# A change to a kernel

A Trainium2 kernel in raw Bass for eight cores. Each change is traced through the code before it is run; then its result is given, and at the end why.

## The inputs

The reference program's inputs, by name, type and shape, before any split over the cores:

~~~text
x: float32 [2, 256, 512]
ctx_4096: float32 [2, 512, 512]
L0_xattn_x1_scale: float32 [1]
L0_xattn_x1_zp: float32 [1]
L0_xattn_x2_scale: float32 [1]
L0_xattn_x2_zp: float32 [1]
L0_ffn_gate_w: float32 [1376, 512]
L0_ffn_up_w: float32 [1376, 512]
L0_ffn_down_w: float32 [512, 1376]
L0_ffn_gate_scale: float32 []
L0_ffn_up_scale: float32 []
L0_ffn_down_scale: float32 []
L1_xattn_Wq: float32 [512, 4096]
L1_xattn_Wk: float32 [512, 512]
L1_xattn_Wv: float32 [512, 512]
L1_xattn_Wo: float32 [4096, 512]
L1_ffn_gate_w: float32 [512, 8]
L1_ffn_expert_w: float32 [8, 512, 512]
L2_xattn_Wq: float32 [512, 4096]
L2_xattn_Wk: float32 [512, 1024]
L2_xattn_Wv: float32 [512, 1024]
L2_xattn_Wo: float32 [4096, 512]
L2_xattn_q_norm_w: float32 [128]
L2_xattn_k_norm_w: float32 [128]
L2_ffn_w1: int32 [5504, 64]
L2_ffn_s1: float32 [11008]
L2_ffn_w2: int32 [5504, 64]
L2_ffn_s2: float32 [11008]
L2_ffn_w3: int32 [5504, 64]
L2_ffn_s3: float32 [11008]
L3_xattn_Wq: float32 [512, 512]
L3_xattn_bq: float32 [512]
L3_xattn_Wk: float32 [512, 512]
L3_xattn_bk: float32 [512]
L3_ffn_router_weight: float32 [64, 512]
L3_ffn_router_bias: float32 [64]
L3_ffn_expert_bias: float32 [64, 512]
~~~

## The kernel

This version passes the check below. Parts that the changes do not touch are left out, as marked.

~~~python
from collections import Counter
from contextlib import ExitStack
import concourse.bass as bass
from concourse import mybir
F32 = mybir.dt.float32
F32R = mybir.dt.float32r
BF16 = mybir.dt.bfloat16
I32 = mybir.dt.int32
ALU = mybir.AluOpType
ACT = mybir.ActivationFunctionType
AX = mybir.AxisListType
CORES = 8
P = 128
B, SQ, D = 2, 256, 512
SC = 512
QUARTERS = CORES // B
OWN = SQ // QUARTERS
KT = D // P
TT = SQ // P
CT = SC // P
KV = SC + SQ
# ... lines 22 to 24 left out
KV_HEADS = {2: 4, 4: 8}
# ... lines 26 to 41 left out
def nibble_of(kind, column):
    return int((kind * HALF + column * INTER) % (2 * GROUP) >= GROUP)
def classes(kind, nibble):
    r = [x for x in range(4) if nibble_of(kind, x) == nibble]
    return slice(r[0], r[1] + 1, r[1] - r[0])
# ... lines 47 to 53 stand in the diff
    return [("DM", n, i) for i in range(parts_of(n))]
def chunk_width(n):
    return 3 * D if CHUNKS[n][0] == "w2" else SLOT
def slot_of(load):
# ... lines 58 to 60 left out
def width_of(load):
    return {"w_dn": D, "w_gu": SLOT // 2}.get(array_of(load), SLOT)
def piece(step):
    _, load, i, n = step
    size = width_of(load) // n
    share = POOL_SHARE.get(array_of(load), 0.625)
    return i * size, i * size + int(size * share), i * size + size
def lo_parts(step):
    lo, mid, hi = piece(step)
    return int(mid > lo) + int(mid < hi)
def split(load, n=1):
    return [(k, load, i, n) for i in range(n) for k in ("HI", "LO")]
# ... lines 73 to 75 left out
def adds(step):
# ... lines 77 to 85 left out
    if k == "DM":
        return {"dq": 1}
# ... lines 88 to 94 left out
        return {"g_full": 1, "g_done": 1, "k_sq": 1, "k_ln": 1, "k_r": 1}
    if k == "QT":
        return {"g_full": 1, "g_done": 1, "hi": 1, "q_sq": 1}
    if k == "QN":
# ... lines 99 to 104 stand in the diff
        return {"t_full": 1, "t_done": 1, "hi": 1}
    if k in ("xqT", "xT", "ct", "rt"):
        return {"t_full": 1, "t_done": 1}
    if k == "S":
        return {"s_full": 1, "s_max": 1, "bias": 1}
    if k == "X":
        return {"exp": 1}
    if k == "R":
        return {"rinv": 1, "p_ready": 1}
    if k in ("T", "KT"):
# ... lines 115 to 128 left out
class Counts:
    def __init__(self):
        self.value = Counter(g_done=2, t_done=2)
    def at(self, sem, more=0):
        return self.value[sem] + more
    def any(self, sem, more=0):
        return self.value[sem] + more > 0
    def even(self, sem, more=0):
        return (self.value[sem] + more) % 2
    def passed(self, step):
        self.value.update(adds(step))
def followed(block, jobs):
    out = []
    for tt in range(tiles_of(block)):
        out += [*jobs[tt], ("bn", block, tt)]
    return out + [("xn", block, tt) for tt in range(tiles_of(block))]
# ... lines 145 to 166 left out
def attention1_steps():
    units = 8 * GROUPS
    per_kv = units // KV_HEADS[2]
    def brought(load, n):
# ... lines 171 to 207 left out
def experts_steps():
    loads = [("AB"[e % 2], "w_ex", e) for e in range(EXPERTS)] + [("A", "w_v4", 0)]
    keys = ("C", "w_k4", 0)
    out = [("begin",), *turned(3), *[("gate", tt) for tt in range(TT)], *split(loads[1])]
    for e in range(EXPERTS - 1):
        out += [("W", loads[n]) for n in (e + 3,) if n < len(loads)]
        out += [("E", e, tt) for tt in range(TT)] + split(loads[e + 2])
        out += [*([("W", keys)] if e == 0 else []), *(split(keys, 4)[2 * e - 2:2 * e] if e else [])]
    return out + followed(4, [[("E", EXPERTS - 1, tt)] for tt in range(TT)])
def attention2_steps():
    n_kv = KV_HEADS[4]
    half = n_kv // 2
    def queries(g):
# ... lines 221 to 229 stand in the diff
        return [(k, g)] if g < n_kv else []
    def fill(g):
        if g >= half:
            return []
        return [("KN", m, 1) for m in range(2 * g + 2, 2 * g + 4)] if g < 2 else [("V", m, 1) for m in range(3 * g - 6, 3 * g - 3)]
    def scores(g):
        return [[[(k, u)] if g < n_kv else [] for k in "SXR"] for u in (2 * g, 2 * g + 1)]
    second_k = ("C", "w_k4", 1)
    (s0, x0, r0), (s1, x1, r1) = scores(0)
    out = [("begin",), ("KN", 0, 0), ("W", queries(0)), ("KN", 1, 0), *turned(4),
           ("KN", 2, 0), ("KN", 3, 0), *[("V", m, 0) for m in range(CT)], *[("KN", m, 0) for m in range(CT, KVT)],
           ("W", queries(1)), ("W", second_k), ("KT", 0), ("V", CT, 0), *split(second_k, 2), ("W", ("C", "w_v4", 1)), ("QT", 0), ("W", ("B", "w_o4", 0)),
           ("V", CT + 1, 0), ("W", queries(2)),
           ("QN", 0), *s0, *s1, *x0, *r0, *x1, *r1,
           ("KN", 0, 1), ("KT", 1), ("KN", 1, 1), ("QT", 1), ("W", queries(3))]
    second = split(("C", "w_v4", 1), 2)
# ... lines 246 to 271 stand in the diff
    return [start_steps(), ffn_steps(), attention1_steps(), experts_steps(), attention2_steps(), ffn2_steps(),
            cross_steps(), router_steps()][:blocks]
def build_program(nc, ins, out, blocks=8):
    ctx = ExitStack()
    with ctx:
        sems = {}
        def sem(name):
            if name not in sems:
                sems[name] = ctx.enter_context(nc.semaphore(name))
            return sems[name]
        def sb(scope, name, shape, dt=F32):
            return scope.enter_context(nc.sbuf_tensor(name, shape, dt))
        def pair(scope, name, shape):
            return (sb(scope, name + "_hi", shape, F32R), sb(scope, name + "_lo", shape, F32R))
        X = sb(ctx, "X", [P, TT, D])
        H = pair(ctx, "H", [P, KT, KV])
        raw = {s: sb(ctx, "raw_" + s, [P, SLOT]) for s in "AB"}
        w = {"B": pair(ctx, "w_B", [P, SLOT])}
        ident = sb(ctx, "ident", [P, P])
        both = sb(ctx, "both", [P, P])
        ones = sb(ctx, "ones", [P, 2])
        ones_bf = sb(ctx, "ones_bf", [P, P], BF16)
        neg_half = sb(ctx, "neg_half", [P, 8])
        small = sb(ctx, "small", [P, 7])
        moments = sb(ctx, "moments", [P, TT, 6])
        mean_var = sb(ctx, "mean_var", [P, TT, 2])
        var = sb(ctx, "var", [P, TT])
# ... lines 299 to 304 stand in the diff
        nbias = sb(ctx, "nbias", [P, 4])
        rsum = sb(ctx, "rsum", [P, 4])
        rinv = sb(ctx, "rinv", [P, 4])
        with ExitStack() as scope:
            for s in "AC":
# ... lines 310 to 318 stand in the diff
            xn = sb(scope, "xn", [P, TT, D])
            ctx_raw = sb(scope, "ctx_raw", [P, CT, D])
            ctxT_raw = sb(scope, "ctxT_raw", [P, KT, SC])
            ctx_q = sb(scope, "ctx_q", [P, CT, D], BF16)
# ... lines 323 to 333 left out
        with ExitStack() as scope:
# ... lines 335 to 338 left out
            KX = [pair(scope, f"KX{i}", [P, KV]) for i in range(2)]
# ... lines 340 to 354 left out
        with ExitStack() as scope:
# ... lines 356 to 362 left out
            KX4 = pair(scope, "KX4", [P, KV])
            OX4 = sb(scope, "OX4", [P, 4, 2 * OWN], F32R)
            QX4 = pair(scope, "QX4", [P, OWN4])
            prob4 = [sb(scope, f"prob4{i}", [P, KV]) for i in range(2)]
# ... lines 367 to 370 left out
            rq = [sb(scope, f"rq{i}", [P, 2]) for i in range(2)]
        with ExitStack() as scope:
            sb(scope, "under_ffn2", [P, 5 * SLOT + TT * D - D])
            dq6 = sb(scope, "dq6", [P, 3 * D])
# ... lines 375 to 390 stand in the diff
            XR = sb(scope, "XR", [P, KT * P])
            r_raw = sb(scope, "r_raw", [P, KT, ROUTED])
            r_bias = sb(scope, "r_bias", [P, ROUTED])
            eb_raw = sb(scope, "eb_raw", [ROUTED, D])
            r_log = sb(scope, "r_log", [P, ROUTED])
            r_exp = sb(scope, "r_exp", [P, ROUTED])
            r_sc = sb(scope, "r_sc", [P, ROUTED])
            r_left = sb(scope, "r_left", [P, ROUTED])
            r_dense = sb(scope, "r_dense", [P, ROUTED])
# ... lines 400 to 406 stand in the diff
        S = [flat[:, 1024 * i:1024 * i + KV] for i in range(2)]
        Y = [banks[:, i, :] for i in range(4)]
# ... lines 409 to 414 stand in the diff
        def latents_all(h, tt):
            return h[:, :, SC + tt * P:SC + tt * P + P]
        def f32(ap):
            return ap.bitcast(F32)
        def hi_half(stacked):
            return stacked[:, :, 0:OWN]
        def lo_half(stacked):
            return stacked[:, :, OWN:2 * OWN]
        def both_halves(ap):
            return ap.rearrange("p k (s n) -> p k s n", s=2)
        def two_copies(ap):
            return ap.unsqueeze(1).to_broadcast([P, 2, OWN])
# ... lines 427 to 447 left out
        block = ctx.enter_context(nc.Block())
        @block.sync
        def _(sp):
            c = Counts()
            def do(step, block):
                k = step[0]
                if k == "start":
                    sp.dma_start(small[:, :], ins["small"]).then_inc(sem("dma_small"), 16)
                    sp.dma_start(X[:, :, :], ins["x"].rearrange("(t p) d -> p t d", p=P)).then_inc(sem("dma_x"), 16)
                    sp.dma_start(ctx_raw[:, :, :], ins["ctx"].rearrange("(t p) d -> p t d", p=P)).then_inc(sem("dma_ctx"), 16)
                elif k == "context":
                    sp.dma_start(ctxT_raw[:, :, :], ins["ctxT"]).then_inc(sem("dma_ctxT"), 16)
                    sp.dma_start(gate_raw[:, :, :], ins["gate_w"]).then_inc(sem("dma_gate"), 16)
# ... lines 461 to 467 stand in the diff
                    if c.any("lo_" + slot):
                        sp.wait_ge(sem("lo_" + slot), c.at("lo_" + slot))
                    n = width_of(step[1])
                    sp.dma_start(raw[slot][:, 0:n], ins[dram][i]).then_inc(sem("dma_" + slot), 16)
                elif k in ("PK", "SC"):
                    n = step[1]
                    which, ch = CHUNKS[n]
                    if n < (BUFFERS if k == "PK" else 2):
                        sp.wait_ge(sem("g_full"), c.at("g_full"))
                        sp.wait_ge(sem("t_full"), c.at("t_full"))
                    elif k == "PK":
                        sp.wait_ge(sem("nib"), c.at("nib"))
                    else:
                        sp.wait_ge(sem("dq"), c.at("dq"))
                    if k == "PK":
                        m = 3 * D if which == "w2" else SLOT // 2
                        sp.dma_start(pk[n % BUFFERS][:, 0:m], ins["packed_" + which][ch]).then_inc(sem(f"dma_pk{n % BUFFERS}"), 16)
# ... lines 485 to 493 stand in the diff
            walk(c, do)
            sp.wait_ge(sem("g_done"), c.at("g_done"))
            sp.dma_start(out, X[0:OWN, 0, :]).then_inc(sem("dma_out"), 16)
            sp.wait_ge(sem("dma_out"), 16)
        @block.tensor
        def _(pe):
# ... lines 500 to 510 left out
            keys_turned, turned_at, heads_out, dequantised, landed = {}, {}, {}, {}, {}
            def over(pair_, f):
                return tuple(f(t) for t in pair_)
            def bank_g():
                pe.wait_ge(sem("g_done"), c.at("g_done", -1))
                return G[c.even("g_full")]
# ... lines 517 to 519 left out
            def weights(slot):
                pe.wait_ge(sem("lo_" + slot), c.at("lo_" + slot))
                return w[slot]
            def do(step, block):
# ... lines 524 to 533 left out
                elif k == "sums":
                    for kt in range(CT):
                        pe.wait_ge(sem("cq"), kt + 1)
# ... lines 537 to 549 left out
                    m.then_inc(sem("g_full"), 1)
                elif k == "GU":
                    i = step[1]
                    w_ = weights("AB"[i % 2])
# ... lines 554 to 561 left out
                    m.then_inc(sem("g_full"), 1)
                elif k == "D":
                    i = step[1]
                    w_ = weights(f"dn{i % 2}")
# ... lines 566 to 573 left out
                elif k in ("V", "KN"):
                    _, m_, chunk = step
                    w_ = weights("C" if k == "KN" or chunk else "B" if block <= 2 else "A")
# ... lines 577 to 586 left out
                    m.then_inc(sem("g_full"), 1)
                elif k == "K":
                    _, g_, n = step
                    w_ = weights("C")
# ... lines 591 to 599 left out
                    m.then_inc(sem("g_full"), 1)
                elif k == "KT":
                    g_ = step[1]
                    if g_ % 4 == 0:
                        pe.wait_ge(sem("g_done"), keys_done[g_ // 4])
# ... lines 605 to 610 left out
                elif k == "q":
                    _, j, half = step
                    w_ = weights("A")
# ... lines 614 to 620 left out
                    m.then_inc(sem("g_full"), 1)
                elif k == "W":
                    landed[step[1][1:]] = c.at("dma_" + step[1][0], 16)
                elif k == "QT":
                    g_ = step[1]
                    slot = "B" if g_ == 0 else "A" if g_ % 2 else "Q"
                    pe.wait_ge(sem("dma_" + slot), landed["w_q4", g_])
# ... lines 628 to 634 left out
                    m.then_inc(sem("g_full"), 1)
# ... lines 636 to 640 left out
                    m.then_inc(sem("g_full"), 1)
                elif k == "S":
                    u = step[1]
                    if block == 2:
                        r = u % 8
                        kv = u // (8 * GROUPS // KV_HEADS[2])
                        pe.wait_ge(sem("g_done"), max(keys_done[kv], queries_done[r // 4]))
                        at = (r // 2 % 2) * SQ + (r % 2) * P
                        a = over(QX, lambda t: t[:, r // 4, at:at + P])
                        keys = KX[kv % 2]
                    else:
                        pe.wait_ge(sem("t_done"), keys_turned[0])
                        pe.wait_ge(sem("g_done"), queries_done[0])
                        a = over(QX4, lambda t: t[:, (u % 2) * P:(u % 2) * P + P])
                        keys = KX4
# ... lines 656 to 660 left out
                    m.then_inc(sem("s_full"), 1)
# ... lines 662 to 685 left out
                    m.then_inc(sem("g_full"), 1)
                elif k == "Wo" and block == 2:
                    half, tt = divmod(step[1], 2)
                    w_ = weights("B")
                    if tt == 0:
                        pe.wait_ge(sem("g_done"), heads_out[0])
                    g = bank_g()
                    for h in range(2):
                        at = (2 * half + h) * D
# ... lines 695 to 711 stand in the diff
                elif k == "gate":
                    tt = step[1]
                    if tt == 0:
                        pe.wait_ge(sem("gate_split"), 1)
                        pe.wait_ge(sem("t_done"), c.at("t_done"))
                    g = bank_g()
# ... lines 718 to 720 left out
                    m.then_inc(sem("g_full"), 1)
                elif k == "E":
                    _, e, tt = step
                    w_ = weights("AB"[e % 2])
# ... lines 725 to 728 left out
                    m.then_inc(sem("g_full"), 1)
                elif k == "DM":
                    dequantised[step[1]] = c.at("dq", 1)
                elif k == "GT":
# ... lines 733 to 737 left out
                    pe.wait_ge(sem("dq"), dequantised[2 * i + 1])
                    for tile in range(4):
                        for which in range(2):
                            for kt in range(KT):
                                m = nc.tensor.matmul(GU2[i % 2][which][:, tile * P:tile * P + P], dq[2 * i + which][:, kt * D + tile * P:kt * D + tile * P + P],
                                                     two_copies(XP[:, kt, :]), start=kt == 0, stop=kt == KT - 1)
                    m.then_inc(sem("i_full"), 1)
                elif k == "D2":
                    kind = step[1]
                    pe.wait_ge(sem("dq"), dequantised[6 + kind])
                    pe.wait_ge(sem("i_done"), max(2, (3 * kind + 2) // 4 + 1))
                    for m_ in range(3):
                        m = nc.tensor.matmul(Y[0], inT[:, 3 * kind + m_, :], dq[6 + kind][:, m_ * D:m_ * D + D],
                                             start=kind + m_ == 0, stop=kind == 3 and m_ == 2)
# ... lines 752 to 770 stand in the diff
                    pe.wait_ge(sem("g_done"), c.at("g_done"))
                    for dt in range(KT):
                        m = nc.tensor.matmul(Y[1], QC[:, dt, :], KC[:, dt, :], start=dt == 0, stop=dt == KT - 1)
                    m.then_inc(sem("c_full"), 1)
                elif k == "ct":
                    pe.wait_ge(sem("c_exp"), 1)
                    t = bank_t()
                    for m_ in range(CT):
# ... lines 779 to 789 stand in the diff
                    pe.wait_ge(sem("t_done"), c.at("t_done"))
                    g = bank_g()
                    for kt in range(KT):
                        m = nc.tensor.matmul(g[:, 0:ROUTED], XR[:, kt * P:kt * P + P], r_raw[:, kt, :], start=kt == 0, stop=kt == KT - 1)
                    m.then_inc(sem("g_full"), 1)
# ... lines 795 to 802 left out
                    nc.tensor.matmul(g, r_T[:, :], eb_raw[:, :], start=True, stop=True).then_inc(sem("g_full"), 1)
# ... lines 804 to 809 left out
        def _(act):
            c = Counts()
            copy = nc.scalar.activation
            def do(step, block):
# ... lines 814 to 816 left out
                elif k == "scale":
                    act.wait_ge(sem("derived"), 1)
                    act.wait_ge(sem("dma_ctx"), 16)
                    for kt in range(CT):
                        copy(ctx_raw[:, kt, :], ctx_raw[:, kt, :], ACT.Identity, bias=sc("z2"), scale=derived[:, 1:2])\
                            .then_inc(sem("scaled"), 1)
# ... lines 823 to 827 left out
                elif k == "context":
                    act.wait_ge(sem("dma_ctxT"), 16)
                    for kt in range(KT):
                        copy(H[0][:, kt, 0:SC], ctxT_raw[:, kt, :], ACT.Copy).then_inc(sem("ctx_hi"), 1)
                elif k == "begin":
# ... lines 833 to 838 left out
                elif k == "HI":
                    _, load, i, n = step
                    slot, (at, _, end) = slot_of(load), piece(step)
                    if c.any("g_full"):
# ... lines 843 to 848 stand in the diff
                    act.wait_ge(sem("t_full"), c.at("t_full", 1))
                    t = T[c.even("t_full")]
                    if block == 7:
                        copy(XR[:, :], t, ACT.Copy).then_inc(sem("t_done"), 1)
                    else:
                        copy((XP if block == 5 else XC)[:, :, :], t.rearrange("p (k n) -> p k n", k=KT)[:, :, 0:OWN], ACT.Copy)\
                            .then_inc(sem("t_done"), 1)
                elif k == "xnT":
                    tt = step[1]
                    act.wait_ge(sem("t_full"), c.at("t_full", 1))
                    src = T[c.even("t_full")].rearrange("p (k n) -> p k n", k=KT)
# ... lines 860 to 862 left out
                elif k == "GU":
                    i = step[1]
                    act.wait_ge(sem("g_full"), c.at("g_full", 1))
                    copy(silu[:, :], G[c.even("g_full")][:, 0:SQ], ACT.Silu, scale=sc("gate")).then_inc(sem("silu"), 1)
                    act.wait_ge(sem("g_done"), c.at("g_done", 1))
                    copy(inner[i % 2][0][:, :], gated[:, :], ACT.Copy).then_inc(sem("hi"), 1)
                elif k == "GT":
                    act.wait_ge(sem("i_full"), c.at("i_full", 1))
                    copy(silu2[step[1] % 2][:, :, :], pairs_of(GU2[step[1] % 2][0])[:, :, 0, :], ACT.Silu).then_inc(sem("silu"), 1)
                elif k == "V":
                    _, m_, chunk = step
                    act.wait_ge(sem("g_full"), c.at("g_full", 1))
                    copy(values(block, m_, chunk, 0), G[c.even("g_full")], ACT.Copy).then_inc(sem("hi"), 1)
                elif k == "K":
                    _, g_, n = step
                    lo, hi = SPAN[n]
                    act.wait_ge(sem("g_full"), c.at("g_full", 1))
                    copy(KX[g_ % 2][0][:, lo:hi], G[c.even("g_full")][:, 0:hi - lo], ACT.Copy).then_inc(sem("hi"), 1)
                elif k == "KN":
                    m_ = step[1]
                    act.wait_ge(sem("g_full"), c.at("g_full", 1))
# ... lines 884 to 892 left out
                elif k == "KT":
                    for half in range(2):
                        act.wait_ge(sem("t_full"), c.at("t_full", half + 1))
                        at = slice(3 * P * half, 3 * P * half + 3 * P)
                        copy(KX4[0][:, at], T[c.even("t_full", half)][:, 0:3 * P], ACT.Copy, scale=qk_w[:, 2:3]).then_inc(sem("hi"), 1)
                elif k == "QN":
                    act.wait_ge(sem("g_done"), c.at("g_done", 1))
# ... lines 900 to 902 left out
                elif k == "q":
                    act.wait_ge(sem("g_full"), c.at("g_full", 1))
                    copy(QX[0][:, step[2], :], G[c.even("g_full")], ACT.Copy, scale=HD ** -0.5).then_inc(sem("hi"), 1)
                elif k == "QT":
                    act.wait_ge(sem("g_full"), c.at("g_full", 1))
# ... lines 908 to 924 left out
                elif k == "PV":
                    act.wait_ge(sem("g_full"), c.at("g_full", 1))
# ... lines 927 to 929 left out
                    else:
                        copy(hi_half(OX4), g[:, 0:OWN4].rearrange("p (h n) -> p h n", n=OWN), ACT.Copy).then_inc(sem("hi"), 1)
# ... lines 932 to 940 left out
                elif k == "ct":
                    act.wait_ge(sem("t_full"), c.at("t_full", 1))
                    copy(PC[:, :], T[c.even("t_full")], ACT.Copy).then_inc(sem("t_done"), 1)
# ... lines 944 to 946 left out
                elif k == "rt":
                    act.wait_ge(sem("t_full"), c.at("t_full", 1))
                    copy(r_T[:, :], T[c.even("t_full")][0:ROUTED, 0:P], ACT.Copy).then_inc(sem("t_done"), 1)
            walk(c, do)
        @block.vector
        def _(dve):
            c = Counts()
            chained = [0]
            brought = {}
# ... lines 956 to 959 left out
            ts, tt_, stt = nc.vector.tensor_scalar, nc.vector.tensor_tensor, nc.vector.scalar_tensor_tensor
            def split_lo(dst, src, hi_, done, more=1):
                dve.wait_ge(sem("hi"), c.at("hi", more))
                tt_(dst, src, f32(hi_), ALU.subtract).then_inc(sem(done), 1)
# ... lines 964 to 966 left out
            def do(step, block):
                k = step[0]
                if k == "start":
                    dve.sem_inc(sem("g_done"), 2)
# ... lines 971 to 978 left out
                    stt(d[:, 5:6], d[:, 2:3], float(SC), d[:, 3:4], ALU.mult, ALU.mult).then_inc(sem("derived"), 1)
                    dve.wait_ge(sem("derived"), 1)
                elif k == "bn":
# ... lines 982 to 985 left out
                        dve.wait_ge(sem("g_done"), c.at("g_done"))
                    chain(nc.vector.bn_stats(moments[:, tt, :], X[:, tt, :]))
                    chain(nc.vector.bn_aggr(mean_var[:, tt, :], moments[:, tt, :]))
                    ts(var[:, tt:tt + 1], mean_var[:, tt, 1:2], 1e-5, None, ALU.add).then_inc(sem("var"), 1)
# ... lines 990 to 1005 left out
                elif k == "quantise":
                    for kt in range(CT):
                        dve.wait_ge(sem("scaled"), kt + 1)
                        rounded(ctx_q[:, kt, :], ctx_raw[:, kt, :], lambda i_: i_.then_inc(sem("cq"), 1))
# ... lines 1010 to 1027 left out
                    dve.wait_ge(sem("g_full"), c.at("g_full", 1))
                    stt(q_tmp[:, :], G[c.even("g_full")], row_bias[:, tt:tt + 1], cz[:, :], ALU.add, ALU.add)\
                        .then_inc(sem("g_done"), 1)
                    dve.wait_ge(sem("g_done"), c.at("g_done", 1))
# ... lines 1032 to 1037 left out
                        .then_inc(sem("g_done"), 1)
# ... lines 1039 to 1047 left out
                elif k == "K":
                    _, g_, n = step
# ... lines 1050 to 1055 left out
                        k_r[m_ % 2][:, :].unsqueeze(2).to_broadcast([P, 4, HD]), ALU.mult).then_inc(sem("g_done"), 1)
# ... lines 1057 to 1062 left out
                elif k == "LO":
                    slot, (_, at, end) = slot_of(step[1]), piece(step)
                    if at < end:
                        dve.wait_ge(sem("hi_" + slot), c.at("hi_" + slot))
                        tt_(w[slot][1][:, at:end], raw[slot][:, at:end], f32(w[slot][0][:, at:end]), ALU.subtract)\
                            .then_inc(sem("lo_" + slot), 1)
# ... lines 1069 to 1072 left out
                        .then_inc(sem("g_done"), 1)
# ... lines 1074 to 1076 left out
                        .then_inc(sem("g_done"), 1)
                elif k == "QN":
                    dve.wait_ge(sem("g_full"), c.at("g_full", 1))
                    ts(qvar[:, :], G[c.even("g_full")][:, 0:2], 1.0 / HD, 1e-6, ALU.mult, ALU.add).then_inc(sem("g_done"), 1)
# ... lines 1081 to 1083 left out
                elif k == "S":
                    u = step[1]
                    dve.wait_ge(sem("s_full"), c.at("s_full", 1))
                    nc.vector.reduce_max(top[:, u % 4:u % 4 + 1], S[u % 2], AX.X).then_inc(sem("s_max"), 1)
                    dve.wait_ge(sem("s_max"), c.at("s_max", 1))
# ... lines 1089 to 1097 left out
                elif k == "T":
                    u = step[1]
                    for half in range(2):
                        src = T[c.even("t_full", half)][:, 0:3 * P].rearrange("p (k n) -> p k n", k=3)
                        hi_, lo_ = (turned_probs(block, u, part, half) for part in range(2))
                        split_lo(lo_, src, hi_, "t_done", more=half + 1)
                elif k == "PV":
                    g = G[c.even("g_full")]
# ... lines 1106 to 1108 left out
                    else:
                        split_lo(lo_half(OX4), g[:, 0:OWN4].rearrange("p (h n) -> p h n", n=OWN), hi_half(OX4), "g_done")
                elif k == "Wo" and block == 2:
                    tt = step[1] % 2
# ... lines 1113 to 1130 stand in the diff
                    chain(tt_(x, Y[0].rearrange("p (r d) -> p r d", r=4), x, ALU.add))
                elif k == "gate":
                    tt = step[1]
                    dve.wait_ge(sem("g_full"), c.at("g_full", 1))
                    nc.vector.tensor_copy(padded[:, tt, 6:WIDE], G[c.even("g_full")][:, 0:EXPERTS]).then_inc(sem("g_done"), 1)
                    if tt == TT - 1:
                        dve.wait_ge(sem("g_done"), c.at("g_done", 1))
# ... lines 1138 to 1146 left out
                        chain(tt_(e_exp[:, :, :], e_exp[:, :, :], chosen[:, :, :], ALU.mult))
                        chain(nc.vector.reduce_sum(e_sum[:, :], e_exp[:, :, :], AX.X))
# ... lines 1149 to 1152 left out
                elif k == "E":
                    _, e, tt = step
                    dve.wait_ge(sem("g_full"), c.at("g_full", 1))
                    dve.wait_ge(sem("g_done"), c.at("g_done"))
                    stt(X[:, tt, :], G[c.even("g_full")], e_w[:, tt, e:e + 1], X[:, tt, :], ALU.mult, ALU.add)\
# ... lines 1158 to 1167 stand in the diff
                    dve.wait_ge(sem(f"dma_pk{n % BUFFERS}"), brought["PK", n])
                    numbers = dq[n][:, 0:chunk_width(n)].bitcast(I32)
                    for nibble, shift in enumerate((MSB, LSB)):
                        if CHUNKS[n][0] == "w2":
                            r = classes(CHUNKS[n][1], nibble)
                            src, dst = (t.rearrange("p (m r d) -> p m r d", m=3, r=4)[:, :, r, :] for t in (pk[n % BUFFERS][:, :], numbers))
                        else:
                            src = pk[n % BUFFERS][:, 0:SLOT // 2].rearrange("p (t h) -> p t h", t=2)
                            dst = numbers.rearrange("p (t b h) -> p t b h", t=2, b=2)[:, :, nibble, :]
                        i_ = ts(dst, src, *shift)
                    i_.then_inc(sem("nib"), 1)
                elif k == "DM":
                    _, n, part = step
# ... lines 1181 to 1183 left out
                    dve.wait_ge(sem(f"dma_scale{n % 2}"), brought["SC", n])
                    tt_(dq[n][:, at], dq[n][:, at].bitcast(I32), scales[n % 2][:, at], ALU.mult).then_inc(sem("dq"), 1)
# ... lines 1186 to 1188 left out
                elif k == "ck":
                    dt = step[1]
                    dve.wait_ge(sem("dma_bc"), 16)
                    dve.wait_ge(sem("g_full"), c.at("g_full", 1))
                    ts(KC[:, dt, :], G[c.even("g_full")], bias_c[:, 1, dt:dt + 1], None, ALU.add).then_inc(sem("g_done"), 1)
                elif k == "cq":
                    dve.wait_ge(sem("dma_bc"), 16)
                    dve.wait_ge(sem("g_full"), c.at("g_full", 1))
                    bias = bias_c[:, 0, :].unsqueeze(2).to_broadcast([P, KT, P])
                    tt_(QC[:, :, :], G[c.even("g_full")].rearrange("p (k n) -> p k n", n=P), bias, ALU.add).then_inc(sem("g_done"), 1)
# ... lines 1199 to 1202 left out
                elif k == "cpv":
                    dve.wait_ge(sem("c_exp"), 1)
                    chain(nc.vector.reciprocal(stat_c[:, 3:4], stat_c[:, 2:3]))
                    dve.wait_ge(sem("g_full"), c.at("g_full", 1))
                    stt(X[:, 0, :], G[c.even("g_full")], stat_c[:, 3:4], X[:, 0, :], ALU.mult, ALU.add).then_inc(sem("g_done"), 1)
                elif k == "rl":
                    dve.wait_ge(sem("dma_rb"), 16)
                    dve.wait_ge(sem("g_full"), c.at("g_full", 1))
                    tt_(r_log[:, :], G[c.even("g_full")][:, 0:ROUTED], r_bias[:, :], ALU.add).then_inc(sem("g_done"), 1)
                elif k == "choose":
                    dve.wait_ge(sem("g_done"), c.at("g_done"))
# ... lines 1214 to 1224 left out
                elif k == "rm":
                    dve.wait_ge(sem("g_full"), c.at("g_full", 1))
                    tt_(X[:, 0, :], G[c.even("g_full")], X[:, 0, :], ALU.add).then_inc(sem("g_done"), 1)
            walk(c, do)
            dve.wait_ge(sem("g_done"), c.at("g_done"))
        @block.gpsimd
        def _(pool):
# ... lines 1232 to 1236 left out
            def split(parts, src, own, done):
                hi_part(parts[0], src).then_inc(sem(own), 1)
                split_count[0] += 1
                pool.wait_ge(sem(own), split_count[0])
                lo_part(parts[1], src, parts[0]).then_inc(sem(done), 1)
            split_count = [0]
            def do(step, block):
# ... lines 1244 to 1262 left out
                elif k == "lows":
                    kt = step[1]
                    pool.wait_ge(sem("ctx_hi"), kt + 1)
                    lo_part(H[1][:, kt, 0:SC], ctxT_raw[:, kt, :], H[0][:, kt, 0:SC]).then_inc(sem("ctx_lo"), 1)
# ... lines 1267 to 1269 left out
                elif k == "LO":
                    slot, (at, end, _) = slot_of(step[1]), piece(step)
                    if at < end:
                        pool.wait_ge(sem("hi_" + slot), c.at("hi_" + slot))
                        lo_part(w[slot][1][:, at:end], raw[slot][:, at:end], w[slot][0][:, at:end]).then_inc(sem("lo_" + slot), 1)
# ... lines 1275 to 1285 left out
def kernel(**inputs):
# ... lines 1287 to 1298 left out
    both = np.stack([gate_t.reshape(KT, P, IT, P), up_t.reshape(KT, P, IT, P)])
# ... lines 1300 to 1329 left out
        "w_xq": tiled(v["L3_xattn_Wq"].T)[None], "w_xk": tiled(v["L3_xattn_Wk"].T)[None],
# ... lines 1331 to 1344 left out
        by_batch.append({"ctx": np.ascontiguousarray(c4), "ctx_rows": np.ascontiguousarray(tiled(c4)[None]),
                         "ctxT": np.ascontiguousarray(c4.T.reshape(KT, P, SC).transpose(1, 0, 2))})
    for core in range(CORES):
# ... lines 1348 to 1351 left out
    ins = {k[3:]: nc.dram_tensor(k, a.shape, _mybir.dt.from_np(a.dtype), kind="ExternalInput").ap() for k, a in in_maps[0].items()}
# ... lines 1353 to 1356 left out
~~~

## The check

Each version is built for the chip and then run in the instruction-level simulator with its race detector on. The run must end, and the outputs must be finite and agree with the reference within bounds. A version can fail by a data race, a semaphore race, a deadlock, NaN or inf, wrong values, a read of memory that it has not written, or a refusal by the build. The simulator fills memory that was never written with NaN and refuses most reads of bytes that still belong to an earlier tile.

## Change 1, to the kernel above

~~~diff
--- before.py
+++ after.py
@@ -47,7 +47,7 @@
 CHUNKS = [("w1", 0), ("w3", 0), ("w1", 1), ("w3", 1), ("w1", 2), ("w3", 2), *[("w2", k) for k in range(4)]]
 BUFFERS = 3
 SLOT = 2048
-POOL_SHARE = {"w_gu": 0.75, "w_dn": 0, "w_o4": 0.5, "w_xk": 1}
+POOL_SHARE = {"w_gu": 0.75, "w_dn": 0, "w_o4": 1, "w_xk": 1}
 def parts_of(n):
     return 3 if CHUNKS[n][0] == "w2" else 2
 def scaled(n):
@@ -99,6 +99,8 @@
         return {"g_full": 1, "g_done": 1, "q_ln": 1, "rq": 1}
     if k in ("V", "PV", "q"):
         return {"g_full": 1, "g_done": 1, "hi": 1}
+    if k == "Wo4":
+        return {"wo_full": 1}
     if k in ("Wo", "E", "gate", "qmm", "ck", "cq", "cpv", "rl", "rm", "fold4"):
         return {"g_full": 1, "g_done": 1}
     if k == "xnT":
@@ -221,9 +223,8 @@
         return ("B" if g == 0 else "A" if g % 2 else "Q", "w_q4", g)
     def of_queries(g):
         return [("W", queries(g))] if g < n_kv else []
-    last_output = ("A", "w_o4", n_kv - 1)
     def of_output(g):
-        return split(("B", "w_o4", g), 2) if g + 1 < n_kv else []
+        return split(("B", "w_o4", g), 2)
     def weights(slot, array, g):
         return [("W", (slot, array, g))] if g < n_kv else []
     def of(k, g):
@@ -246,26 +247,30 @@
     for g in range(n_kv):
         (s0, x0, r0), (s1, x1, r1) = scores(g + 1)
         b = of_output(g)
-        numbers = [("DS", g - half)] if g >= half else []
-        later = {half - 1: [("PK", 0), ("SC", 0), ("PK", 1)], half: [("SC", 1), ("PK", 2)], half + 1: [("W", last_output), ("PK", 3)],
-                 half + 2: [("PK", 4)], half + 3: [("PK", 5)]}.get(g, [])
-        mid = {half + 1: [*scaled(0), ("SC", 2)], half + 2: [*scaled(1), ("SC", 3)], half + 3: [*split(last_output, 2), *scaled(2), ("SC", 4)]}.get(g, [])
-        out += [("T", 2 * g), *of("QN", g + 1), *s0, ("T", 2 * g + 1), *s1, *x0, *x1, *r0, *r1,
-                *([("Wo", g - 1)] if g else []), *of("KT", g + 2), *b, *numbers, *of("QT", g + 2), *of_queries(g + 4), *mid,
-                *(second[2:] if g == 2 else []), ("PV", g), *later, *fill(g),
-                *(weights("B", "w_o4", g + 1) if g + 2 < n_kv else []), *(second[0:2] if g == 1 else [])]
-    return out + [("Wo", n_kv - 1), *followed(5, [[("fold4",)]])]
+        keys = split(("C", "w_xk", 0), 2)
+        more_v = {1: second[0:2], 2: [*second[2:], ("W", ("C", "w_xk", 0))]}.get(g, [])
+        brought = {half - 1: [("PK", 0), ("SC", 0), ("PK", 1), ("SC", 1), ("PK", 2)], half + 1: [("SC", 2), ("PK", 3)], half + 2: [("SC", 3), ("PK", 4)]}.get(g, [])
+        if g == n_kv - 1:
+            out += [("T", 2 * g), ("Wo4", g - 1), *b[0:2], ("T", 2 * g + 1), *b[2:], ("ck", 1), *scaled(2), ("SC", 4), ("PK", 5), ("PV", g), ("ck", 2),
+                    ("DS", 3), ("Wo4", g)]
+            continue
+        out += [("T", 2 * g), *of("QN", g + 1), *s0, ("T", 2 * g + 1), *s1, *x0, *x1, *([("DM", g - half - 1, 1)] if g > half else []), *r0, *r1,
+                *([("Wo4", g - 1)] if g else []), *of("KT", g + 2), *b, ("W", ("B", "w_o4", g + 1)), *([("DS", g - half)] if g >= half else []),
+                *of("QT", g + 2), *of_queries(g + 4), *(keys[2 * (g - half):2 * (g - half) + 2] if g >= half else []),
+                *([("DM", g - half, 0)] if half <= g < half + 2 else []), *([("ck", 0)] if g == half + 2 else []),
+                ("PV", g), *brought, *fill(g), *more_v]
+    return out + followed(5, [[("fold4",)]]) + [("ck", 3)]
 def ffn2_steps():
-    keys, queries, rows = ("B", "w_xk", 0), ("Q", "w_xq", 0), ("C", "ctx_rows", 0)
+    queries, rows = ("R", "w_xq", 0), ("Q", "ctx_rows", 0)
     def dequantised(n):
         return [("DS", n), *scaled(n)]
-    out = [("begin",), ("W", keys), ("W", queries), *scaled(3), ("SC", 5), ("PK", 6), ("xT", 5), *split(keys, 2),
-           *dequantised(4), ("SC", 6), ("PK", 7), *dequantised(5), ("SC", 7), ("PK", 8), ("GT", 0),
-           *dequantised(6), ("SC", 8), ("PK", 9), *dequantised(7), ("SC", 9), ("GT", 1), ("W", rows),
-           *dequantised(8), *dequantised(9), ("GT", 2), ("ck", 0), *[("D2", kind) for kind in range(4)]]
-    return out + followed(6, [[("fold",)]]) + [("ck", 1), ("ck", 2)]
+    out = [("begin",), *scaled(3), ("SC", 5), ("PK", 6), ("xT", 5),
+           *dequantised(4), ("SC", 6), ("PK", 7), *dequantised(5), ("SC", 7), ("PK", 8), ("GT", 0), ("W", queries), ("W", rows),
+           *dequantised(6), ("SC", 8), ("PK", 9), *dequantised(7), ("SC", 9), ("GT", 1),
+           *dequantised(8), *dequantised(9), ("GT", 2), *[("D2", kind) for kind in range(4)]]
+    return out + followed(6, [[("fold",)]])
 def cross_steps():
-    return [("begin",), ("xT", 6), ("ck", 3), ("cq",), ("cs",), ("ct",), *followed(7, [[("cpv",)]])]
+    return [("begin",), ("xT", 6), ("cq",), ("cs",), ("ct",), *followed(7, [[("cpv",)]])]
 def router_steps():
     return [("begin",), ("xT", 7), ("rl",), ("choose",), ("rx",), ("rt",), ("rm",)]
 def blocks_of_steps(blocks):
@@ -299,6 +304,7 @@
         rstd = sb(ctx, "rstd", [P, TT])
         qk_w = sb(ctx, "qk_w", [P, 3])
         eps = sb(ctx, "eps", [P, 1])
+        bias_c = sb(ctx, "bias_c", [P, 2, KT])
         gate_raw = sb(ctx, "gate_raw", [P, KT, EXPERTS])
         gate_w = pair(ctx, "gate_w", [P, KT, EXPERTS])
         top = sb(ctx, "top", [P, 4])
@@ -310,9 +316,7 @@
                 w[s] = pair(scope, "w_" + s, [P, SLOT])
         with ExitStack() as scope:
             raw["Q"] = sb(scope, "raw_Q", [P, SLOT])
-            dq4 = sb(scope, "dq4", [P, SLOT])
-            dq1 = sb(scope, "dq1", [P, SLOT])
-            dq2 = sb(scope, "dq2", [P, SLOT])
+            raw["R"] = sb(scope, "raw_R", [P, SLOT])
         with ExitStack() as scope:
             sb(scope, "under_ffn1", [P, 4 * SLOT])
             raw["C"] = sb(scope, "raw_C", [P, SLOT])
@@ -375,16 +379,15 @@
             dq7 = sb(scope, "dq7", [P, 3 * D])
             pk = [sb(scope, f"pk{i}", [P, 3 * D], I32) for i in range(BUFFERS)]
             scales = [sb(scope, f"scale{i}", [P, SLOT]) for i in range(2)]
-            dq3 = sb(scope, "dq3", [P, SLOT])
+            KC = sb(scope, "KC", [P, KT, SC])
             dq9 = sb(scope, "dq9", [P, 3 * D])
-            KC = sb(scope, "KC", [P, KT, SC])
+            dq4 = sb(scope, "dq4", [P, SLOT])
             dq5 = sb(scope, "dq5", [P, SLOT])
             inT = sb(scope, "inT", [P, HT, 2 * OWN])
             XP = sb(scope, "XP", [P, KT, OWN])
             silu2 = [sb(scope, f"silu2{i}", [P, 4, OWN]) for i in range(2)]
             XC = sb(scope, "XC", [P, KT, OWN])
             QC = sb(scope, "QC", [P, KT, P])
-            bias_c = sb(scope, "bias_c", [P, 2, KT])
             stat_c = sb(scope, "stat_c", [P, 4])
             prob_c = sb(scope, "prob_c", [P, SC])
             PC = sb(scope, "PC", [P, CT * P])
@@ -400,7 +403,7 @@
             r_top = sb(scope, "r_top", [P, 8])
             r_stat = sb(scope, "r_stat", [P, 5])
             r_T = sb(scope, "r_T", [ROUTED, P])
-            dq = [raw["C"], dq1, dq2, dq3, dq4, dq5, dq6, dq7, raw["A"], dq9]
+            dq = [raw["R"], raw["Q"], raw["A"], raw["C"], dq4, dq5, dq6, dq7, raw["B"], dq9]
         acc4 = X[:, 1, :]
         banks = ctx.enter_context(nc.psum_tensor("banks", [P, 8, 512], F32))
         flat = banks[:, :, :].rearrange("p b n -> p (b n)")
@@ -409,6 +412,7 @@
         T = [banks[:, 4 + i, :] for i in range(2)]
         G = [banks[:, 6 + i, :] for i in range(2)]
         GU2 = [[Y[2], Y[3]], [Y[0], Y[1]]]
+        WOA = banks[:, 0:4, :].rearrange("p (s b) n -> p s b n", b=2)[:, :, 1, KV - 512:]
         SPAN = {0: (0, SC), 1: (SC, KV)}
         def latents(h, kt, tt):
             return h[:, kt, SC + tt * P:SC + tt * P + P]
@@ -461,7 +465,9 @@
                     sp.dma_start(qk_w[:, 0:2], ins["qk_norm"]).then_inc(sem("dma_qk"), 16)
                 elif k == "W":
                     slot, dram, i = step[1]
-                    if slot == "C" and block in (3, 5):
+                    if block == 5:
+                        sp.wait_ge(sem("i_full"), c.at("i_full"))
+                    if slot == "C" and block == 3:
                         sp.wait_ge(sem("g_full"), c.at("g_full"))
                     if block == 4 and slot != "C":
                         sp.wait_ge(sem("g_full"), c.at("g_full"))
@@ -485,9 +491,10 @@
                     else:
                         m = 3 * D if which == "w2" else SLOT
                         sp.dma_start(scales[n % 2][:, 0:m], ins["scale_" + which][ch]).then_inc(sem(f"dma_scale{n % 2}"), 16)
+                elif k == "begin" and block == 4:
+                    sp.dma_start(bias_c[:, :, :], ins["b_cross"]).then_inc(sem("dma_bc"), 16)
                 elif k == "begin" and block == 5:
                     sp.wait_ge(sem("xn"), c.at("xn"))
-                    sp.dma_start(bias_c[:, :, :], ins["b_cross"]).then_inc(sem("dma_bc"), 16)
                     sp.dma_start(r_raw[:, :, :], ins["router_w"]).then_inc(sem("dma_r"), 16)
                     sp.dma_start(r_bias[:, :], ins["router_b"]).then_inc(sem("dma_rb"), 16)
                     sp.dma_start(eb_raw[:, :], ins["expert_b"]).then_inc(sem("dma_eb"), 16)
@@ -695,17 +702,19 @@
                         m = mm3(g, over(OX, lambda t: t[:, half, h * SQ + tt * P:h * SQ + tt * P + P]),
                                 over(w_, lambda t: t[:, at:at + D]), h == 0, h == 1)
                     m.then_inc(sem("g_full"), 1)
-                elif k == "Wo":
-                    w_ = weights("A" if step[1] == KV_HEADS[4] - 1 else "B")
+                elif k == "Wo4":
+                    g_ = step[1]
+                    w_ = weights("B")
                     pe.wait_ge(sem("g_done"), heads_out[0])
-                    g = bank_g()
-                    for h in range(4):
-                        for part in range(2):
-                            m = nc.tensor.matmul(g, OX4[:, h, :], w_[part][:, h * D:h * D + D], start=h + part == 0,
-                                                 stop=h == 3 and part == 1)
-                    m.then_inc(sem("g_full"), 1)
+                    for half in range(2):
+                        for h in range(4):
+                            for part in range(2):
+                                at = h * D + half * (D // 2)
+                                m = nc.tensor.matmul(WOA[:, half, :], OX4[:, h, :], w_[part][:, at:at + D // 2], start=g_ + h + part == 0,
+                                                     stop=g_ == KV_HEADS[4] - 1 and h == 3 and part == 1)
+                    m.then_inc(sem("wo_full"), 1)
                 elif k == "fold4":
-                    pe.wait_ge(sem("g_done"), c.at("g_done"))
+                    pe.wait_ge(sem("acc"), 1)
                     pe.wait_ge(sem("folds"), 1)
                     g = bank_g()
                     nc.tensor.matmul(g, both[:, :], acc4, start=True, stop=True).then_inc(sem("g_full"), 1)
@@ -752,19 +761,19 @@
                     m.then_inc(sem("d_full"), 1)
                 elif k == "ck":
                     dt = step[1]
-                    w_ = weights("B")
+                    w_ = weights("C")
                     g = bank_g()
                     for kt in range(KT):
                         m = mm3(g, over(w_, lambda t: t[:, kt * D + dt * P:kt * D + dt * P + P]),
                                 over(H, lambda h: h[:, kt, 0:SC]), kt == 0, kt == KT - 1)
                     m.then_inc(sem("g_full"), 1)
                 elif k == "cq":
-                    pe.wait_ge(sem("dma_Q"), 16)
+                    pe.wait_ge(sem("dma_R"), 16)
                     pe.wait_ge(sem("t_done"), c.at("t_done"))
                     g = bank_g()
                     for dt in range(KT):
                         for kt in range(KT):
-                            m = nc.tensor.matmul(g[:, dt * P:dt * P + P], raw["Q"][:, kt * D + dt * P:kt * D + dt * P + P],
+                            m = nc.tensor.matmul(g[:, dt * P:dt * P + P], raw["R"][:, kt * D + dt * P:kt * D + dt * P + P],
                                                  two_copies(XC[:, kt, :]), start=kt == 0, stop=kt == KT - 1)
                     m.then_inc(sem("g_full"), 1)
                 elif k == "cs":
@@ -779,11 +788,11 @@
                         m = nc.tensor.transpose(t[:, m_ * P:m_ * P + P], prob_c[:, m_ * P:m_ * P + P], ident[:, :])
                     m.then_inc(sem("t_full"), 1)
                 elif k == "cpv":
-                    pe.wait_ge(sem("dma_C"), c.at("dma_C"))
+                    pe.wait_ge(sem("dma_Q"), c.at("dma_Q"))
                     pe.wait_ge(sem("t_done"), c.at("t_done"))
                     g = bank_g()
                     for kt in range(CT):
-                        m = nc.tensor.matmul(g, PC[:, kt * P:kt * P + P], raw["C"][:, kt * D:kt * D + D], start=kt == 0, stop=kt == CT - 1)
+                        m = nc.tensor.matmul(g, PC[:, kt * P:kt * P + P], raw["Q"][:, kt * D:kt * D + D], start=kt == 0, stop=kt == CT - 1)
                     m.then_inc(sem("g_full"), 1)
                 elif k == "rl":
                     pe.wait_ge(sem("dma_r"), 16)
@@ -843,6 +852,8 @@
                         act.wait_ge(sem("g_full"), c.at("g_full"))
                     if c.any("d_full"):
                         act.wait_ge(sem("d_full"), c.at("d_full"))
+                    if c.any("wo_full"):
+                        act.wait_ge(sem("wo_full"), c.at("wo_full"))
                     act.wait_ge(sem("dma_" + slot), c.at("dma_" + slot))
                     copy(w[slot][0][:, at:end], raw[slot][:, at:end], ACT.Copy).then_inc(sem("hi_" + slot), 1)
                 elif k == "xT":
@@ -1113,18 +1124,13 @@
                     dve.wait_ge(sem("g_full"), c.at("g_full", 1))
                     dve.wait_ge(sem("g_done"), c.at("g_done"))
                     tt_(X[:, tt, :], G[c.even("g_full")], X[:, tt, :], ALU.add).then_inc(sem("g_done"), 1)
-                elif k == "Wo":
-                    dve.wait_ge(sem("g_full"), c.at("g_full", 1))
-                    if step[1] == 0:
-                        g = G[c.even("g_full")]
-                        tt_(acc4[0:OWN], g[0:OWN], X[0:OWN, 0, :], ALU.add)
-                        nc.vector.tensor_copy(acc4[OWN:2 * OWN], g[OWN:2 * OWN]).then_inc(sem("g_done"), 1)
-                    else:
-                        dve.wait_ge(sem("g_done"), c.at("g_done"))
-                        tt_(acc4, G[c.even("g_full")], acc4, ALU.add).then_inc(sem("g_done"), 1)
+                elif k == "Wo4":
+                    if step[1] == KV_HEADS[4] - 1:
+                        dve.wait_ge(sem("wo_full"), c.at("wo_full", 1))
+                        nc.vector.tensor_copy(acc4.rearrange("p (s n) -> p s n", s=2), WOA).then_inc(sem("acc"), 1)
                 elif k == "fold4":
                     dve.wait_ge(sem("g_full"), c.at("g_full", 1))
-                    nc.vector.tensor_copy(X[:, 0, :], G[c.even("g_full")]).then_inc(sem("g_done"), 1)
+                    tt_(X[:, 0, :], G[c.even("g_full")], X[:, 0, :], ALU.add).then_inc(sem("g_done"), 1)
                 elif k == "fold":
                     dve.wait_ge(sem("d_full"), c.at("d_full"))
                     x = X[:, 0, :].rearrange("p (d r) -> p r d", r=4)
@@ -1158,10 +1164,10 @@
                         .then_inc(sem("g_done"), 1)
                 elif k == "DS":
                     n = step[1]
-                    if n == 0:
+                    if n == 3:
                         dve.wait_ge(sem("lo_C"), c.at("lo_C"))
                     elif n == 8:
-                        dve.wait_ge(sem("lo_A"), c.at("lo_A"))
+                        dve.wait_ge(sem("lo_B"), c.at("lo_B"))
                     else:
                         dve.wait_ge(sem("g_full"), c.at("g_full"))
                         dve.wait_ge(sem("t_full"), c.at("t_full"))
~~~

### Trace

1. Hunks in order.
- `POOL_SHARE["w_o4"]` goes from 0.5 to 1, so all low parts of w_o4 go to GpSimd.
- New step kind `Wo4` adds `wo_full`.
- `last_output` is gone; all eight w_o4 groups use slot B.
- The group loop is rescheduled: PK, SC, DS and DM steps are reordered within block 4, the `ck` steps move into it, and w_xk moves to slot C.
- Block 5 loses `ck` and keys; queries go to slot R and rows to slot Q. Block 6 loses `ck` 3.
- `bias_c` moves to the outer scope. dq1, dq2, dq3 and the old dq4 go; raw R is added; KC and dq4 move; the `dq` list is remapped.
- `WOA` is a view on PSUM banks 0 to 3.
- SP: an `i_full` wait for W in block 5; the bias_c load goes to block 4.
- PE: `Wo4` accumulates in `WOA`; `fold4` waits `acc`; `ck`, `cq` and `cpv` change slots.
- ACT: HI waits `wo_full`.
- DVE: `Wo4` copies once; `fold4` adds X; the DS guards change.

2. w_o4 low parts. `piece` with share 1 gives mid = hi, so `lo_parts` is 1 (GpSimd). DVE's LO has at = end and skips; GpSimd's runs. `weights("B")` waits the matching count. Closed by `int(mid > lo) + int(mid < hi)`.

3. Slot B reuse. In trip g: `Wo4(g-1)`, then HI/LO of w_o4 g, then W for g+1. HI overwrites w["B"], read by `Wo4(g-1)`. Is it held back? `act.wait_ge(sem("wo_full"), c.at("wo_full"))` is g at that point, i.e. Wo4(0..g-1) done. The load of g+1 waits `lo_B`. At g=6 W brings group 7; trip 7 loads nothing more. Ordered.

4. OX4. PV(g)'s ACT copy waits for PV(g)'s `g_full`, and on PE PV(g) follows Wo4(g-1). The Trainium skill's TensorE page says matmuls complete in program order, so Wo4(g-1) has read OX4 by then. Ordered.

5. Quantised chunks, with half = 4. DS 0 at g=4 (raw R), DS 1 at g=5 (raw Q, after QT(6) in trip 4), DS 2 at g=6 (raw A, after QT(7) in trip 5), DS 3 at g=7 (raw C, guarded by `lo_C`). DM: (0,0) at 4, (0,1) and (1,0) at 5, (1,1) at 6, both of chunk 2 at 7; chunk 3 opens block 5. SC 2 at g=5 reuses scale0 after DM(0,1), SC 3 at g=6 follows DM(1,1), SC 4 follows scaled(2). PK 3, 4 and 5 reuse pk0, pk1 and pk2 after DS 0, 1 and 2. No buffer is replaced early.

6. Slot C. w_xk is loaded after the second w_v4 halves at g=2, and the load waits on `lo_C`. Its HI parts run at g=4 and 5, after the last V fill (m 3 to 5) in trip 3, and wait `g_full`. `ck` 0 runs at g=6. Ordered. KC's bytes in block 4 depend on allocations that are left out; the addresses cannot be formed here.

7. Block 5 loads. W of R and Q follows `GT 0`; the SP wait is `i_full` ≥ 1, so dq[0] and dq[1] have been read. `cpv` and `cq` read Q and R under the new names. DS 8 in raw B waits `lo_B`. These agree.

8. Residual. Formerly rows 0:64 of X entered acc4 and `both` copied them to both halves. Now `fold4` adds X[:, 0, :] directly, so rows 64:128 receive a different residual. Does the output see that? `xT` keeps columns `0:OWN` in blocks 5 and 6 (block 7 copies the whole tile), and the output is `X[0:OWN, 0, :]`; later work is by row. Rows 0:64 get g + X once. DVE writes acc4 behind `wo_full` 8 and PE waits `acc`. No damage to the output follows.

9. What does `WOA` cover? banks[:, 0:4] split as (s b), b = 1, gives banks 1 and 3; KV - 512 = 256, so columns 256:512 of each. `S[0]` = flat[0:768] is bank 0 plus bank 1 columns 0:256; `S[1]` is bank 2 plus bank 3 columns 0:256. Bytes are disjoint, but the banks are shared. Output width is 256 fp32, legal in one bank.

10. Who else starts a group there? `start=g_ + h + part == 0` is true only for g_ = 0, so WOA stays one group across eight heads. Between its parts PE issues S. Trip 1: S(4), S(5), Wo4(0). Trip 2: S(6), S(7), Wo4(1). Each S must begin afresh in bank 1 or 3, since it replaces S(u-2) there and nothing printed zeroes it. The S matmul lines (656 to 660) are left out, but fresh scores need a start on columns 0:256. The Trainium skill's PSUM page says a first matmul clears the written bits of the whole 2 KiB bank in the quadrants it writes, data aside, and a later non-starting matmul overwrites where bits are clear. The score output spans 128 partitions (`a` is P columns), all four quadrants.

11. Run the values. Wo4(0): bits set, WOA = W0. S(6) clears bank 1, S(7) clears bank 3. Wo4(1), h=0, part=0, start false: bits clear, so W0 is overwritten; the other seven matmuls of each half add, giving W1. Trip 3: S(8) and S(9), then W2 alone. The pattern holds to trip 6: S(14), S(15), then Wo4(5), giving W5. Trip 7 has no S: Wo4(6) and Wo4(7) add. At the copy, WOA = W5 + W6 + W7, and W0 to W4 are lost. This hangs only on PE program order, so every schedule shows it. On the chip, by that page, the result is finite, and five of eight contributions are missing from the residual.

12. Same bank, different engines. After S(2g+3), PE issues Wo4(g-1), whose waits are `lo_B` and `heads_out[0]`; neither covers `s_max` or `exp` of the scores just written. DVE's `reduce_max(..., S[u % 2])` on bank 3 and ACT's exp may read while PE writes bank 3 columns 256:512. The PSUM page calls that a collision even at disjoint columns. Whether it is flagged depends on the detector counting banks rather than bytes, and on the overlap in time.

13. Weighing. Slot reuse, counts and dequantisation order close. Two faults stand: the lost written bits (certain on every schedule) and the unordered bank sharing (possible, and it would be reported earlier if banks are checked). The certain one ranks first. The forecast is wrong values, with a bank conflict as the alternative.

Verdict before the run: it gives wrong values (chance of passing: 10 in 100).

### Result

The version failed with a data race.

~~~text
PsumBankConflict: PSUM bank conflict (core 0): PE WRITE(banks) and the earlier DVE READ(banks) both use PSUM bank 1, partitions 0-31, and nothing orders them: the earlier instruction is DVE instruction #665 and engine PE is only synchronized with DVE instructions through #663.
Prior Instruction I-7515 : DVE TensorReduce wait:S[s_full]>=69 out=[dt.float32@top_set:[[4, 128], [1, 1]]] in=[dt.float32@banks_set:[[4096, 128], [1, 768]]] op=AluOpType.max axis=AxisListType.X  update:S[s_max]++1
Current Instruction I-3701 :  PE Matmult wait:S[g_done]>=131 out=[dt.float32@banks_set+768:[[4096, 128], [1, 256]]] in=[dt.float32r@w_B_hi_set:[[2048, 128], [1, 256]], dt.float32r@OX4_set:[[512, 128], [1, 128]]] start_tensor_calc=True stop_tensor_calc=False tile_size=(128, 128) tile_position=(0, 0) 
~~~

## Trying a fix

Step 12 found it: PE's `Wo4(0)` (start true, offset 768, waiting `g_done` 131) writes bank 1 while DVE's #665 (`s_full` 69) reads `S[0]`; PE knows only #663. Steps 10 and 11 make `WOA` lose sums too, so each head needs a G bank and an `acc4` addition.

~~~diff
--- before.py
+++ after.py
@@ -101,5 +101,5 @@
         return {"g_full": 1, "g_done": 1, "hi": 1}
     if k == "Wo4":
-        return {"wo_full": 1}
+        return {"g_full": 1, "g_done": 1}
     if k in ("Wo", "E", "gate", "qmm", "ck", "cq", "cpv", "rl", "rm", "fold4"):
         return {"g_full": 1, "g_done": 1}
@@ -413,5 +413,4 @@
         G = [banks[:, 6 + i, :] for i in range(2)]
         GU2 = [[Y[2], Y[3]], [Y[0], Y[1]]]
-        WOA = banks[:, 0:4, :].rearrange("p (s b) n -> p s b n", b=2)[:, :, 1, KV - 512:]
         SPAN = {0: (0, SC), 1: (SC, KV)}
         def latents(h, kt, tt):
@@ -704,16 +703,14 @@
                     m.then_inc(sem("g_full"), 1)
                 elif k == "Wo4":
-                    g_ = step[1]
                     w_ = weights("B")
                     pe.wait_ge(sem("g_done"), heads_out[0])
-                    for half in range(2):
-                        for h in range(4):
-                            for part in range(2):
-                                at = h * D + half * (D // 2)
-                                m = nc.tensor.matmul(WOA[:, half, :], OX4[:, h, :], w_[part][:, at:at + D // 2], start=g_ + h + part == 0,
-                                                     stop=g_ == KV_HEADS[4] - 1 and h == 3 and part == 1)
-                    m.then_inc(sem("wo_full"), 1)
+                    g = bank_g()
+                    for h in range(4):
+                        for part in range(2):
+                            m = nc.tensor.matmul(g, OX4[:, h, :], w_[part][:, h * D:h * D + D], start=h + part == 0,
+                                                 stop=h == 3 and part == 1)
+                    m.then_inc(sem("g_full"), 1)
                 elif k == "fold4":
-                    pe.wait_ge(sem("acc"), 1)
+                    pe.wait_ge(sem("g_done"), c.at("g_done"))
                     pe.wait_ge(sem("folds"), 1)
                     g = bank_g()
@@ -853,6 +850,4 @@
                     if c.any("d_full"):
                         act.wait_ge(sem("d_full"), c.at("d_full"))
-                    if c.any("wo_full"):
-                        act.wait_ge(sem("wo_full"), c.at("wo_full"))
                     act.wait_ge(sem("dma_" + slot), c.at("dma_" + slot))
                     copy(w[slot][0][:, at:end], raw[slot][:, at:end], ACT.Copy).then_inc(sem("hi_" + slot), 1)
@@ -1126,7 +1121,10 @@
                     tt_(X[:, tt, :], G[c.even("g_full")], X[:, tt, :], ALU.add).then_inc(sem("g_done"), 1)
                 elif k == "Wo4":
-                    if step[1] == KV_HEADS[4] - 1:
-                        dve.wait_ge(sem("wo_full"), c.at("wo_full", 1))
-                        nc.vector.tensor_copy(acc4.rearrange("p (s n) -> p s n", s=2), WOA).then_inc(sem("acc"), 1)
+                    dve.wait_ge(sem("g_full"), c.at("g_full", 1))
+                    if step[1] == 0:
+                        nc.vector.tensor_copy(acc4, G[c.even("g_full")]).then_inc(sem("g_done"), 1)
+                    else:
+                        dve.wait_ge(sem("g_done"), c.at("g_done"))
+                        tt_(acc4, G[c.even("g_full")], acc4, ALU.add).then_inc(sem("g_done"), 1)
                 elif k == "fold4":
                     dve.wait_ge(sem("g_full"), c.at("g_full", 1))
~~~

Banks 1 and 3 hold scores alone again, and each head's group opens and closes in one G bank guarded by `bank_g`. HI's `g_full` wait covers the last reader of slot B, and `fold4` waits for all additions. The counts rise by eight on every engine alike. What remains is a fault that the first one hid: the moved `KC` and `raw_R`, written in block 4, or the earlier loads into pk2 and scale1, may overlap tensors whose allocations are left out. Chance of passing: 77 in 100.

The patched version gave wrong values.

~~~text
output 0 (2, 256, 512): relative error 1.332e-01 (under 2e-2 is asked for); farthest at (1, 109, 50): 43.743614196777344 for 3.3974971771240234
~~~

### A second try, on top of the first

The bank conflict is gone and its repair stands; a scheduling fault that it hid now shows, and the trace missed it. In trip 1, `second[0:2]` splits only the first half of the second w_v4 into `w_C`. In trip 2, `fill(2)` emits V 0, 1 and 2 of chunk 1, and `*more_v`, with `second[2:]`, comes after it. `weights("C")` waits only for the `lo_C` count at that place, so columns 1024 to 2047 still hold the second w_k4. The V lines are left out, but they likely multiply all four kt blocks; half of that sum is then finite and wrong, with every access ordered. Before the change `second[2:]` stood before `PV` and `fill`. It must return there; the w_xk load can stay behind `fill`.

~~~diff
--- before.py
+++ after.py
@@ -249,5 +249,5 @@
         b = of_output(g)
         keys = split(("C", "w_xk", 0), 2)
-        more_v = {1: second[0:2], 2: [*second[2:], ("W", ("C", "w_xk", 0))]}.get(g, [])
+        more_v = {1: second[0:2], 2: [("W", ("C", "w_xk", 0))]}.get(g, [])
         brought = {half - 1: [("PK", 0), ("SC", 0), ("PK", 1), ("SC", 1), ("PK", 2)], half + 1: [("SC", 2), ("PK", 3)], half + 2: [("SC", 3), ("PK", 4)]}.get(g, [])
         if g == n_kv - 1:
@@ -259,5 +259,5 @@
                 *of("QT", g + 2), *of_queries(g + 4), *(keys[2 * (g - half):2 * (g - half) + 2] if g >= half else []),
                 *([("DM", g - half, 0)] if half <= g < half + 2 else []), *([("ck", 0)] if g == half + 2 else []),
-                ("PV", g), *brought, *fill(g), *more_v]
+                *(second[2:] if g == 2 else []), ("PV", g), *brought, *fill(g), *more_v]
     return out + followed(5, [[("fold4",)]]) + [("ck", 3)]
 def ffn2_steps():
~~~

Every V of chunk 1 now follows both halves of w_v4, and its `lo_C` wait counts them. HI of the second half waits `g_full`, as before the change, and the w_xk load still waits for the last low part that reads `raw_C`. No count total changes, and all engines walk the same list. The open risk is `KC` taking the old place of dq3 one trip earlier than dq3 was written, over a tensor whose allocation is left out. Chance of passing: 80 in 100.

The patched version passed the check.

The run confirms both patches together; the patched version was not run on a chip. They cure both faults: no output group shares a score bank, and both halves of w_v4 are split before the V steps of chunk 1. The second try guessed that the left-out V lines use all four kt blocks; the pass fits that. Given up are the sum kept in `WOA` and the later place of `second[2:]`. The overlaps that the tries feared, of `KC`, `raw_R`, pk2 and scale1, did not show in the run.

## Why change 1 failed

The rule is the PSUM page's: two engines on one bank and quadrant must be ordered, even at disjoint columns. Before the change, `Wo` wrote `g = bank_g()`, bank 6 or 7, behind a `g_done` wait that covers the last reader of that bank, and DVE added each group into `acc4` in SBUF. The page's measurements on trn2 found the collision error in every execute in which such accesses overlapped, and mostly wrong data for the reader, so the harm is real; how often they would overlap here was not run.

The wrong values of the first try follow another rule. `weights` waits for the low parts that the step list has counted so far, not for a whole array. A step placed between the two halves of a split therefore passes its wait with half of the slot still old. Before the change, `second[2:]` stood ahead of these V steps in the list, so the same `lo_C` wait counted both halves.

The trace in hindsight. Step 12 had the kind of conflict but treated it as doubtful: "Whether it is flagged depends on the detector counting banks rather than bytes, and on the overlap in time." The result counts as a data race, and the message names a bank and speaks of missing order ("nothing orders them"), not of overlap. Step 13 then ranked it below the lost written bits. Yet `Wo4` for group 0, in trip 1, already lacks the order, while the overwriting of W0 begins at `Wo4` for group 1, in trip 2. Step 12 names the reduce on bank 3, and the message one on bank 1; nothing printed orders either of them before the `Wo4` write.

Steps 10 and 11 recount correctly: W5 + W6 + W7 would remain, by the PSUM page's zero-region rule. The matmul lines of S are left out, so its start there is inferred, and the loss was not run to a comparison. In the patched version each `Wo4` starts with `start=h + part == 0`, and the sum is kept in `acc4`.

Step 6 missed the second fault. It set the w_xk load against "the second w_v4 halves at g=2" and the last V fill, which guards against replacing a slot too early. It did not ask whether the first V fill, in the same trip 2, already had both halves. Step 13's "Slot reuse, counts and dequantisation order close" was too wide: the `lo_C` count before those V steps does not cover the second half. The wrong values of the first try, and their cure by the second, showed it.

To carry over. When a change puts an accumulator into unused columns of a PSUM bank that other steps use, look for an order, by one wait or by a chain of them, between any two accesses by different engines to the same bank and quadrant, whatever the columns. Then check whether another group's start clears the accumulator's written bits between its matmuls. When it also moves steps in a list from which the waits are counted, check that every part of an array that a step reads is prepared before that step in the list: otherwise the step's wait is met while that part still holds old data, and no race need be reported.
